# Four-layer graph network with sorted-edge segment sums and residual node updates

A Trainium2 kernel in raw Bass, and a series of changes to it. Each change is traced through the code, then its result is given.

The kernel sorts 50,000 edges by destination and by source into 440 columns of 128 slots, grouped by blocks of 16 node columns, and writes the records to DRAM with indirect DMAs. Each of four layers then runs a node phase over seven chunks of 112 node columns and an edge phase over 55 groups of eight slot columns. In the edge phase the tensor engine sums messages per column in PSUM, the vector engine runs a sum that restarts at each block, and the sync engine stores the running sums and loads back each block's last column. A final update multiplies those sums by a folded weight, applies SiLU and a last matrix, and adds the result to `x`. The engines run from separate instruction streams in one block, and explicit semaphores carry the order between them.

## The inputs

The reference program's inputs, by name, type and shape:

~~~text
x: float32 [100000, 16]
src: int32 [50000]
dst: int32 [50000]
edge_attr_2: float32 [50000, 2]
edge_attr_8: float32 [50000, 8]
edge_weight: float32 [50000]
node_vec1: float32 [100000, 1]
L0_gnn_weight: float32 [16]
L0_gnn_self_loop_weight: float32 []
L1_gnn_weight: float32 [4, 4, 16, 16]
L2_gnn_ln_g_n: float32 [16]
L2_gnn_ln_b_n: float32 [16]
L2_gnn_We_n: float32 [8, 128]
L2_gnn_be_n: float32 [128]
L2_gnn_Wr_n: float32 [16, 8]
L2_gnn_b_n: float32 [8]
L2_gnn_ln_g_r: float32 [16]
L2_gnn_ln_b_r: float32 [16]
L2_gnn_We_r: float32 [8, 128]
L2_gnn_be_r: float32 [128]
L2_gnn_Wr_r: float32 [16, 8]
L2_gnn_b_r: float32 [8]
L3_gnn_W_msg_tp: float32 [16, 8, 16]
L3_gnn_W_msg_lin: float32 [16, 16]
L3_gnn_W_upd_tp: float32 [16, 16, 16]
L3_gnn_W_upd_lin: float32 [16, 16]
~~~

## The kernel

This version passes the check below. Parts that the changes do not touch are left out, as marked.

~~~python
import concourse.bass as bass
from concourse import mybir
from contextlib import ExitStack
P = 128
N, E, D = 100000, 50000, 16
COLS = 784
NPAD = P * COLS
BC = 16
NB = COLS // BC
BW = BC * D
JB = 13
NBS = 4 * JB
JW = JB * 28
CH = 112
NCH = COLS // CH
CW = CH * D
PER = CH // BC
FULL = N // COLS
LAST = N - FULL * COLS
WIDE = FULL // 16 * 16
ET = E // P
REST = E - ET * P
EC = 392
VS, GS = 14, 28
NAT = ET + 1
T = 440
G = 8
GROUPS = T // G
RING = 4
FD, FS = 21, 13
D_EW, D_SRC, D_LO, D_HI, D_REV, D_FWD = 0, 1, 2, 3, 4, 12
S_FWD, S_UV, S_DST, S_LO, S_HI = 0, 8, 10, 11, 12
T2 = 8
A9 = T2 + 1
HALF = 8
ZW = T
EPS = 1e-5
class Steps:
    def __init__(self, eng, sem):
        self.eng, self.sem, self.k = eng, sem, 0
    def did(self, instruction):
        self.k += 1
        instruction.then_inc(self.sem, 1)
    def settle(self):
        self.eng.wait_ge(self.sem, self.k)
def build_gnn(nc, x_in, src_in, dst_in, attr2_in, attr8_in, attr8_rev_in, ew_in, w0_in, slw_in, w1_in,
# ... lines 47 to 50 left out
    ALU, ACT, AX = mybir.AluOpType, mybir.ActivationFunctionType, mybir.AxisListType
    NORM_MSG = float((D * T2) ** -0.5)
    NORM_UPD = float((D * D) ** -0.5)
    NORM_LIN = float(D ** -0.5)
    ctx = ExitStack()
    with ctx:
        def sb(name, shape, dt=f32):
            return ctx.enter_context(nc.sbuf_tensor(name, shape, dt))
        def sem(name):
            return ctx.enter_context(nc.semaphore(name))
        table = nc.dram_tensor("table", (NPAD, D), f32)
        rec_by = [nc.dram_tensor("edges_by_dst", (P * T, FD), f32),
                  nc.dram_tensor("edges_by_src", (P * T, FS), f32)]
        scan = [nc.dram_tensor(f"scan{s}", (P, T * BW), f32) for s in range(2)]
        scan_by_column = nc.dram_tensor("scan_by_column", (P, T * BW), f32)
# ... lines 66 to 100 left out
        def stage(words, dt=f32):
            nonlocal at
            at += words
            ap = x[:, at - words:at]
            return ap.bitcast(dt) if dt != f32 else ap
# ... lines 106 to 109 left out
        OH = h[:, 0:NBS * EC // 2].bitcast(bf16).rearrange("p (j u) -> p j u", j=NBS)
        JG = NBS * GS
# ... lines 112 to 129 left out
        def late(words):
            nonlocal nat_at
            nat_at += words
            return natD[:, nat_at - words:nat_at]
        W1 = late(2048)
        W2 = [late(576), late(576)]
        W3 = late(1024)
        Wroot = [late(P), late(P)]
        Wfin = late(P)
        mlinT, upd = late(P), late(256)
        featT = late(2 * P)
        basis = late(G * D)
        prod = late(2048)
        rootT = late(4 * P)
        rootH = late(2 * P)
        W4 = W1
        uA = prod[:, 0:CW]
        assert nat_at <= NAT * FD, nat_at
        sq2 = natS[:, 0:CW]
        small2 = natS[:, 4096:4096 + 4 * CH]
        outer, outerT = prod[:, 1024:1536], prod[:, 1536:2048]
        wide = [natS[:, i * 1024:(i + 1) * 1024] for i in range(4)]
        sums_in = [work[:, i * 2048:(i + 1) * 2048] for i in range(2)]
        siluT, tC = work[:, 4096:4096 + CW], work[:, 4096 + CW:4096 + 2 * CW]
        tD = natD[:, 2048:2048 + CW]
        halves = [prod[:, i * 512:(i + 1) * 512] for i in range(4)]
        accs = [[prod, work[:, 6144:8192]]] + [[natS[:, i * 2048:(i + 1) * 2048] for i in range(2)]] * 3
        psK = ctx.enter_context(nc.psum_tensor("psK", [P, 2048], f32))
        psX = ctx.enter_context(nc.psum_tensor("psX", [P, 2048], f32))
        psT = psX[:, 0:512]
        psP = [psX[:, 512:1024], psX[:, 1024:1536]]
        psR = psX[:, 1536:2048]
        product_at = psP + [psK[:, 0:512], psK[:, 512:1024]]
        raw = [psR[:, 256 + i * P:256 + (i + 1) * P] for i in range(2)]
        psQ = [psX[:, 0:1024], psX[:, 1024:2048]]
        pre = [ps[:, :].rearrange("p (b c) -> p b c", c=512)[:, :, 0:JW] for ps in (psX, psK)]
        mixb = psK[:, 0:CW]
        means = [psX[:, i * CH:(i + 1) * CH] for i in range(2)]
        sdevs = [psX[:, 512 + i * 512:512 + i * 512 + CH] for i in range(2)]
# ... lines 169 to 210 left out
        def v3(ap, f=D):
            return ap.rearrange("p (u f) -> p u f", f=f)
        def node_rows(t):
            return t.ap().rearrange("(p c) f -> p (c f)", p=P)
        def slots(s):
            return rec_by[s].ap().rearrange("(p t) f -> p (t f)", p=P)
        def at_chunk(t, c):
            return t[:, c * CW:(c + 1) * CW]
        FIELDS = [FD, FS]
        ORDER = [0, 1, 0, 1]
        LO, HI, ROW = [D_LO, S_LO], [D_HI, S_HI], [D_SRC, S_DST]
        def field(l, k, f, n=1):
            F = FIELDS[ORDER[l]]
            return v3(rec[k][:, 0:G * F], F)[:, :, f:f + n]
        def turns(g, n):
            return g // n + 1
        def past(l, k, n):
            return l * ((GROUPS - k + n - 1) // n)
        def fetched(l, g):
            return 16 * (past(l, g % RING, RING) + turns(g, RING))
        def gathered(l, g):
            return 16 * G * (past(l, g % RING, RING) + turns(g, RING))
        def kept_runs(l, g):
            return 16 * (past(l, g % 2, 2) + turns(g, 2))
        MASKS = 12
        CLEARED = 12
        IDS = 16 * 4
        ATTRS = 16 * 8
        SMALL = 16 * 2
        WEIGHTS = 16 * (2 + 8 * 13)
        LATE = 16 * 9
        NATIVE = 16 * NAT
        TWOS = COLS // 8 - GROUPS
        def root_block(g):
            return (2 * g, 2) if g < TWOS else (g + TWOS, 1)
        QUADS = CH // 4
        DEEP = 4
        LAG = DEEP - 1
        PARTS = [(0, 4), (4, 3), (7, 4), (11, 3)]
        def bank_S(c, j):
            return 8 * c + j
        def bank_U(c, j):
            return 8 * c + 4 + j
        def products(q):
            return (wide[q % DEEP].rearrange("p (u k i) -> p u k i", k=D, i=D),
                    halves[q % DEEP].rearrange("p (u k i) -> p u k i", k=D, i=D // 2))
        block = ctx.enter_context(nc.Block())
        @block.sync
        def _(sp):
            def load(o, i, signal):
                sp.dma_start(o, i).then_inc(signal, 16)
            sp.wait_ge(cleared, CLEARED)
            with nc.allow_non_contiguous_dma(reason="the last column of edges and small weights"):
# ... lines 264 to 271 left out
                def empty(s):
                    sp.dma_start(slots(s).rearrange("p (k w) -> p k w", w=ZW),
                                 zeros[:, None, :].to_broadcast([P, FIELDS[s] * T // ZW, ZW]))\
                        .then_inc(zeroed[s], 16)
                empty(0)
                load(w0[:, :], w0_in[None, :].to_broadcast([P, D]), small_in)
                load(slw1[:, :], slw_in[None, :].to_broadcast([P, 1]), small_in)
                sp.wait_ge(unstaged, 1)
                sp.wait_ge(copied, 6)
                for a, b in ((0, WIDE), (WIDE, FULL)):
                    load(x[a:b, :], x_in[a * COLS:b * COLS, :].rearrange("(p c) f -> p (c f)", c=COLS), x_in_sem)
# ... lines 283 to 301 left out
                for l in range(4):
                    s, e = ORDER[l], ed[l]
                    F = FIELDS[s]
                    def fetch(g):
                        sp.dma_start(rec[g % RING][:, 0:G * F], slots(s)[:, g * (G * F):(g + 1) * (G * F)])\
                            .then_inc(rec_in[g % RING], 16)
                    def keep_run(g):
                        sp.wait_ge(e["run"], G * g + G)
                        to = scan_by_column if l == 3 else scan[l % 2]
                        sp.dma_start(to.ap()[:, g * (G * BW):(g + 1) * (G * BW)], accs[l][g % 2])\
                            .then_inc(run_out[g % 2], 16)
                    if l < 2:
                        sp.wait_ge(placed[l], NATIVE)
                    for g in range(RING):
                        fetch(g)
                    if l == 0:
                        for v in range(8):
                            load(mlinT[0:D, D * v:D * v + D], Wmlin_in.rearrange("q h -> h q"), late_in)
                        load(v3(upd[0:D, :]), Wupd_in.rearrange("i h k -> h i k"), late_in)
                    for g in range(GROUPS - RING):
                        sp.wait_ge(e["spread"], g + 1)
                        sp.wait_ge(e["lo"], g + 1)
                        fetch(g + RING)
                        if g:
                            keep_run(g - 1)
                    for g in range(GROUPS - RING - 1, GROUPS):
                        keep_run(g)
                    for g in (GROUPS - 2, GROUPS - 1):
                        sp.wait_ge(run_out[g % 2], kept_runs(l, g))
                    for c in range(NCH):
                        if l < 3:
                            if c >= 2:
                                sp.wait_ge(nd[l + 1]["took" if l else "mixed"], c - 1)
                            to, signal = tin[c % 2], nd[l + 1][f"load{c % 2}"]
                        else:
                            if c >= 2:
                                sp.wait_ge(up["prod"], (c - 1) * QUADS)
                            to, signal = sums_in[c % 2], up[f"load{c % 2}"]
                        whole = scan[l % 2] if l < 3 else scan_by_column
                        for j in range(0, PER):
                            t = sp.value_load(last[s][0:1, bass.ds(j + c * PER, 1)], min_val=0, max_val=T - 1)
                            sp.dma_start(to[:, bass.ds(j * BW, BW)], whole.ap()[:, bass.ds(t * BW, BW)])\
                                .then_inc(signal, 16)
        @block.gpsimd
        def _(pool):
            pool.memset(ident[:, :], 0.0).then_inc(masks, 1)
            pool.memset(lower[:, :], 1.0).then_inc(masks, 1)
            pool.memset(rowmask[:, :], 1.0).then_inc(masks, 1)
            pool.memset(padmask[:, :], 1.0).then_inc(masks, 1)
            pool.memset(allones[:, :], 1.0).then_inc(masks, 1)
            pool.iota(iota1[:, :], pattern=[[1, P]], base=1, channel_multiplier=0,
                      allow_small_or_imprecise_dtypes=True).then_inc(masks, 1)
            pool.iota(iotaT, pattern=[[1, T]], base=0, channel_multiplier=0,
                      allow_small_or_imprecise_dtypes=True).then_inc(masks, 1)
            pool.wait_ge(masks, 4)
            pool.affine_select(out=ident[:, :], in_=ident[:, :], compare_op=ALU.not_equal, fill=1.0, base=0,
# ... lines 358 to 367 left out
            def place(s):
                F, nat = FIELDS[s], (natD, natS)[s]
                pool.wait_ge(zeroed[s], 16)
                pool.wait_ge(copied, 6)
                for v in range(VS):
                    pool.wait_ge(places[s], v + 1)
                    for u in range(v * GS, min(v * GS + GS, NAT)):
                        n = REST if u == ET else P
                        pool.indirect_dma_start(
                            out=rec_by[s].ap(), out_offset=bass.IndirectOffsetOnAxis(ap=pos[s][0:n, u:u + 1], axis=0),
                            in_=nat[0:n, u * F:(u + 1) * F], in_offset=None).then_inc(placed[s], 16)
            place(0)
            for l in range(4):
# ... lines 381 to 384 left out
                for g in range(GROUPS):
                    k = g % RING
                    pool.wait_ge(rec_in[k], fetched(l, g))
                    if g >= RING:
                        pool.wait_ge(used, g - RING + 1)
                    for u in range(G):
                        pool.indirect_dma_start(
# ... lines 392 to 397 left out
            def finish(c):
                xs = x[:, bass.ds(c * CW, CW)]
                pool.wait_ge(up["emptied"], bank_U(c, 3) + 1)
                pool.wait_ge(up["resid"], c + 1)
                nc.gpsimd.tensor_tensor(xs, xs, tC, ALU.add).then_inc(up["done"], 1)
            def update(c, first):
                xs = x[:, bass.ds(c * CW, CW)]
                for q in range(QUADS):
                    if q == 17 and not first:
                        finish(c - 1)
                    if q == 21:
                        nc.gpsimd.tensor_tensor(xs, xs, h[:, bass.ds(c * CW, CW)], ALU.add).then_inc(up["resid"], 1)
                    w, hf = products(q)
                    pool.wait_ge(up["used"], c * QUADS + (q + 1))
                    nc.gpsimd.tensor_tensor(hf, w[:, :, :, 0:8], w[:, :, :, 8:16], ALU.add).then_inc(up["half"], 1)
            update(0, True)
            for c in range(1, NCH):
                update(c, False)
        @block.tensor
        def _(pe):
            pe.wait_ge(masks, MASKS)
            def count(s):
                pe.wait_ge(in_block, s + 1)
                if s:
                    pe.wait_ge(kept, 1)
                for w, ps in ((allones, psX), (lower, psK)):
                    for b in range(4):
                        for v in range(VS):
                            k = nc.tensor.matmul(v3(ps[:, b * 512:b * 512 + JW], GS), w[:, :],
                                                 OH[:, b * JB:(b + 1) * JB, v * GS:(v + 1) * GS],
                                                 start=v == 0, stop=v == VS - 1)
                    k.then_inc(counted, 1)
                pe.wait_ge(places[s], VS)
                nc.tensor.transpose(psK[:, 0:P], first128, ident[:, :]).then_inc(firstT, 1)
                pe.wait_ge(hits, s + 1)
                nc.tensor.matmul(psK[:, 512:512 + T], onesf, hitT, start=True, stop=True).then_inc(firstT, 1)
            count(0)
            count(1)
            pe.wait_ge(kept, 2)
            def spin(n):
                for _ in range(n):
                    nc.tensor.matmul(psT[:, 256:512], ident[:, :], keep[0][:, 0:256], start=True, stop=True)
            for l in range(4):
# ... lines 441 to 450 left out
                def sums_of(q, tiles):
                    par = q % 2
                    for t in tiles:
# ... lines 454 to 460 left out
                        else:
                            k = nc.tensor.matmul(psK[:, o:o + BW], lo, spread[par][:, o:o + BW], start=True, stop=True)
                        k.then_inc(e["summed"], 1)
                def sums(q, half):
                    if half == 0:
                        pe.wait_ge(e["spread"], q + 1)
                        pe.wait_ge(e["lo"], q + 1)
                    if q:
                        pe.wait_ge(e["run"], q * G + (4 * half + 4 - G))
                    sums_of(q, range(4 * half, 4 * half + 4))
                def late_product(g, m):
                    s, row, high, w = parts[m]
                    if g == 1:
                        pe.wait_ge(e["used"], m + 1)
                    elif g > 1:
                        pe.wait_ge(e["run"], (g - 2) * G + 2 * (m - 1))
                    nc.tensor.matmul(psK[:, (m - 2) * 512:(m - 2) * 512 + w.shape[1]],
                                     featT[row:row + high, s * P:(s + 1) * P], w[row:row + high, :],
                                     start=True, stop=True).then_inc(e["prod"], 1)
                def upper_sums(g):
                    pe.wait_ge(e["spread"], g)
                    pe.wait_ge(e["lo"], g)
                    if g > 1:
                        pe.wait_ge(e["run"], (g - 1) * G)
                    sums_of(g - 1, range(4, 8))
                def lower_sums(g):
                    for b in range(2):
                        pe.wait_ge(e["used"], g * n + 3 + b)
                        sums_of(g - 1, (2 * b, 2 * b + 1))
                def product(g, m):
                    s, row, high, w = parts[m]
                    if g:
                        pe.wait_ge(e["used"], (g - 1) * n + (m + 1))
                    nc.tensor.matmul(psP[m % 2][:, 0:w.shape[1]], featT[row:row + high, s * P:(s + 1) * P],
                                     w[row:row + high, :],
                                     start=True, stop=True).then_inc(e["prod"], 1)
                def root_rows(g):
                    pe.wait_ge(root_s["rows"], g + 1)
                    for b in range(root_block(g)[1]):
                        nc.tensor.transpose(psT[:, 256 + b * P:256 + (b + 1) * P], rootH[:, b * P:(b + 1) * P],
                                            ident[:, :])
                def root_products(g):
                    pe.wait_ge(root_s["rowsS"], g + 1)
                    if g:
                        pe.wait_ge(root_s["added"], g)
                    for b in range(root_block(g)[1]):
                        for s in range(2):
                            kk = nc.tensor.matmul(psR[:, b * P:(b + 1) * P],
                                                  rootT[:, (2 * s + b) * P:(2 * s + b + 1) * P],
                                                  Wroot[s], start=s == 0, stop=s == 1)
                    kk.then_inc(root_s["sums"], 1)
                def outer_products(g):
                    pe.wait_ge(e["outer"], g + 1)
# ... lines 514 to 519 left out
                    for m in range(4):
                        a = nc.tensor.matmul(psP[0][:, m * P:(m + 1) * P], outerT[:, m * P:(m + 1) * P], W1[:, 0:P],
                                             start=True, stop=True)
                    a.then_inc(e["prod"], 1)
                for g in range(GROUPS):
                    k = g % RING
# ... lines 526 to 531 left out
                        nc.tensor.transpose(psT[:, (k % 2) * P:(k % 2 + 1) * P], rows[k][:, :], ident[:, :])\
                            .then_inc(e["bandT"], 1)
                        pe.wait_ge(e["bandS"], g + 1)
                        for m in range(2):
                            product(g, m)
                    if l == 2:
                        for m in range(2, 4):
                            late_product(g, m)
                        root_products(g)
                        if g:
                            upper_sums(g)
                            lower_sums(g)
                    elif g:
                        for half in range(2):
                            sums(g - 1, half)
                            if l == 0:
                                spin(4 + 2 * half)
                sums(GROUPS - 1, 0)
                sums(GROUPS - 1, 1)
                if l == 1:
                    pe.wait_ge(late_in, LATE)
                    nc.tensor.matmul(psR[:, 0:256], mlinT[0:D, :], upd[0:D, :], start=True, stop=True)\
                        .then_inc(w4_psum, 1)
                    pe.wait_ge(w4_ready, 1)
            def next_bank(n):
                if n >= 4:
                    pe.wait_ge(up["emptied"], n - 3)
                return (n % 4) * 512
            def silu_rows(c, j):
                pe.wait_ge(up["silu"], 2 * c + (1 + j // 2))
                o = next_bank(bank_S(c, j))
                b0, nb = PARTS[j]
                for b in range(nb):
                    k = nc.tensor.transpose(psK[:, o + b * P:o + (b + 1) * P], tC[:, (b0 + b) * P:(b0 + b + 1) * P],
                                            ident[:, :])
                k.then_inc(up["filled"], 1)
            def step_update(c, j):
                o = next_bank(bank_U(c, j))
                b0, nb = PARTS[j]
                for b in range(nb):
                    k = nc.tensor.matmul(psK[:, o + b * P:o + (b + 1) * P],
                                         siluT[:, (b0 + b) * P:(b0 + b + 1) * P], Wfin, start=True, stop=True)
                k.then_inc(up["filled"], 1)
            def step(c, first):
                for q in range(QUADS):
                    if not first:
                        if q in (1, 2, 6, 7):
                            silu_rows(c - 1, (1, 2, 6, 7).index(q))
                        if q in (9, 10, 12, 13):
                            step_update(c - 1, (9, 10, 12, 13).index(q))
                    if q == 0:
                        pe.wait_ge(up[f"load{c % 2}"], (c // 2 + 1) * (16 * PER))
                    if not first or q >= 2:
                        pe.wait_ge(up["used"], c * QUADS + (q - 1))
                    for j in range(2):
                        b, m = q // 2, 2 * (q % 2) + j
                        two = slice(32 * m, 32 * m + 32)
                        k = nc.tensor.matmul(psQ[q % 2][:, j * 512:(j + 1) * 512], sums_in[c % 2][two, b * P:(b + 1) * P],
                                             W4[two, m * 512:(m + 1) * 512], start=True, stop=True)
                    k.then_inc(up["prod"], 1)
            step(0, True)
            for c in range(1, NCH):
                step(c, False)
            for j in range(4):
                silu_rows(NCH - 1, j)
            for j in range(4):
                step_update(NCH - 1, j)
        @block.scalar
        def _(act):
            S = nc.scalar
            act.wait_ge(attrs_in, ATTRS)
            nd_, ns_ = v3(natD[:, :], FD), v3(natS[:, :], FS)
            S.activation(nd_[:, :, D_REV:D_REV + T2], v3(r8_s, T2)[:, 0:NAT, :], ACT.Copy).then_inc(copied, 1)
            S.activation(nd_[:, :, D_FWD + 1:D_FWD + A9], v3(a8_s, T2)[:, 0:NAT, :], ACT.Copy).then_inc(copied, 1)
            S.activation(nd_[:, :, D_EW], ew_s[:, 0:NAT], ACT.Copy).then_inc(copied, 1)
            S.activation(ns_[:, :, S_FWD:S_FWD + T2], v3(a8_s, T2)[:, 0:NAT, :], ACT.Copy).then_inc(copied, 1)
            S.activation(ns_[:, :, S_UV:S_UV + 2], v3(a2_s, 2)[:, 0:NAT, :], ACT.Copy).then_inc(copied, 1)
            var = small[:, CH:2 * CH]
            total2, sdev2 = small2[:, 2 * CH:3 * CH], small2[:, 3 * CH:4 * CH]
            def square(n, c, which=""):
                act.wait_ge(n["center" + which], c + 1)
                S.activation(sq2 if which else sq[c % 2], at_chunk(h, c), ACT.Square).then_inc(n["square" + which], 1)
            def root(n, c):
                act.wait_ge(n["varsum"], c + 1)
                S.activation(sdevs[c % 2], var, ACT.Sqrt, bias=eps[:, :], scale=1.0 / D).then_inc(n["sdev"], 1)
            def store(n, c):
                act.wait_ge(n["norm"], c + 1)
                act.dma_start(at_chunk(node_rows(table), c), at_chunk(h, c)).then_inc(n["store"], 16)
            def nodes(l):
                n = nd[l]
                def scaled(c):
                    if c:
                        act.wait_ge(n["took"], c)
                    S.activation(mixb, at_chunk(h, c), ACT.Copy, scale=slw1[:, :]).then_inc(n["scaled"], 1)
                def relu(c):
                    act.wait_ge(n["mixed"], c + 1)
                    S.activation(mixb, mixb, ACT.Relu).then_inc(n["relu"], 1)
                if l == 2:
                    def root2(c):
                        act.wait_ge(n["varsum2"], c + 1)
                        S.activation(sdev2, total2, ACT.Sqrt).then_inc(n["sdev"], 1)
                    for c in range(NCH + 2):
# ... lines 634 to 661 left out
                def hat_factors(g):
                    k = g % RING
                    act.wait_ge(rec_in[k], fetched(l, g))
                    hv = hats[g % 2][:, :].rearrange("p (u c n) -> p u c n", c=2, n=4)
                    for m in range(4):
                        a = S.activation(hv[:, :, :, m], field(l, k, S_UV, 2), ACT.Abs, scale=1.5,
                                         bias=hatb[:, m:m + 1])
                    a.then_inc(e["hatsraw"], 1)
                    act.wait_ge(e["hatsraw"], g + 1)
                    S.activation(hats[g % 2][:, :], hats[g % 2][:, :], ACT.Relu, scale=-1.0, bias=one[:, :])\
                        .then_inc(e["hats"], 1)
# ... lines 673 to 683 left out
                def root_rows(g):
                    o, nb = root_block(g)
                    S.activation(rootH[:, 0:nb * P], h[:, o * P:(o + nb) * P], ACT.Copy).then_inc(root_s["rows"], 1)
# ... lines 687 to 745 left out
            HW = CW // 2
            def emptied(n, out, j, scale=1.0):
                act.wait_ge(up["filled"], n + 1)
                b0, nb = PARTS[j]
                o = (n % 4) * 512
                return S.activation(out[:, b0 * P:(b0 + nb) * P], psK[:, o:o + nb * P], ACT.Copy, scale=scale)\
                    .then_inc(up["emptied"], 1)
            def silu(c, half):
                act.wait_ge(up["preact"], 2 * c + (half + 1))
                S.activation(tC[:, half * HW:(half + 1) * HW], tD[:, half * HW:(half + 1) * HW], ACT.Silu,
                             scale=NORM_UPD).then_inc(up["silu"], 1)
            def move(c, j):
                emptied(bank_S(c, j), siluT, j)
            def take_update(c, j):
                emptied(bank_U(c, j), tC, j, NORM_LIN)
            def store_out(c):
                for a, b in ((0, WIDE), (WIDE, FULL)):
                    act.dma_start(out[a * COLS:b * COLS, :].rearrange("(p c) f -> p (c f)", c=COLS)
                                  [:, bass.ds(c * CW, CW)], x[a:b, bass.ds(c * CW, CW)]).then_inc(stored, 16)
            def step(c, first):
                if not first:
                    move(c - 1, 0)
                    move(c - 1, 1)
                    silu(c - 1, 1)
                    move(c - 1, 2)
                    move(c - 1, 3)
                    for j in range(4):
                        take_update(c - 1, j)
                if not first:
                    act.wait_ge(up["done"], c)
                silu(c, 0)
                if not first:
                    store_out(c - 1)
            step(0, True)
            for c in range(1, NCH):
                step(c, False)
            move(NCH - 1, 0)
            move(NCH - 1, 1)
            silu(NCH - 1, 1)
            move(NCH - 1, 2)
            move(NCH - 1, 3)
            act.wait_ge(up["done"], NCH)
            store_out(NCH - 1)
            act.dma_start(out[FULL * COLS:N, :].rearrange("(p c) f -> p (c f)", p=1),
                          x[FULL:FULL + 1, 0:LAST * D]).then_inc(stored, 16)
            act.wait_ge(stored, 16 * (2 * NCH + 1))
        @block.vector
        def _(dve):
            V = nc.vector
            own = Steps(dve, dve_step)
            def clear(t, value=0.0):
                V.memset(t, value).then_inc(cleared, 1)
# ... lines 798 to 813 left out
            def bc(ap, f=D):
                return ap[:, :, None].to_broadcast([P, ap.shape[1], f])
            def keys(s):
                n = ids[s]
                nat, F = (natD, natS)[s], FIELDS[s]
                fields = v3(nat[:, :], F)
                own.did(V.tensor_scalar(ki[0], n, 4, None, ALU.arith_shift_right))
                own.settle()
                own.did(V.tensor_scalar(ki[1], ki[0], 2675.0, None, ALU.mult))
                own.settle()
                own.did(V.tensor_scalar(ki[2], ki[1], 17, None, ALU.arith_shift_right))
                own.settle()
                own.did(V.tensor_scalar(fields[:, :, LO[s]], ki[2][:, 0:NAT], -1.0, -1.0, ALU.mult, ALU.add))
                own.did(V.scalar_tensor_tensor(ki[3], ki[2], -float(COLS), n, ALU.mult, ALU.add))
                own.settle()
                own.did(V.tensor_scalar(ki[5], ki[3], 4, None, ALU.arith_shift_right))
                own.settle()
                own.did(V.tensor_copy(keyb[s], ki[5]))
                own.did(V.scalar_tensor_tensor(fields[:, :, HI[s]], ki[5][:, 0:NAT], -float(BC), ki[3][:, 0:NAT],
                                               ALU.mult, ALU.add))
                own.did(V.tensor_copy(fields[:, :, ROW[s]].bitcast(i32), ids[1 - s][:, 0:NAT]))
                own.settle()
            def sort(s):
                for j in range(NBS):
                    own.did(V.tensor_scalar(OH[:, j, :], keyb[s], float(j), None, ALU.is_equal))
                own.settle()
                V.tensor_tensor(OH[:, :, ET:EC], OH[:, :, ET:EC],
                                padmask[:, None, :].to_broadcast([P, NBS, 2]), ALU.mult).then_inc(in_block, 1)
                A, B, C, I = tiny
                E4 = before_g.rearrange("p (b j g) -> p b j g", b=4, g=GS)
                all4 = psX[:, :].rearrange("p (b c) -> p b c", c=512)[:, :, 0:JW]\
                    .rearrange("p b (j g) -> p b j g", g=GS)
                def b4(t):
                    return t.rearrange("p (b j) -> p b j", b=4)
                dve.wait_ge(counted, 2 * s + 1)
                own.did(V.tensor_reduce(b4(A), all4, AX.X, ALU.add))
                own.settle()
                own.did(V.tensor_scalar(tiny_i, A, 127.0, None, ALU.add))
                own.settle()
                own.did(V.tensor_scalar(last[s][:, :], tiny_i, 7, None, ALU.arith_shift_right))
# ... lines 854 to 867 left out
                for g in range(1, GS):
                    own.did(V.tensor_tensor(E4[:, :, :, g], E4[:, :, :, g - 1], all4[:, :, :, g - 1], ALU.add))
                    own.settle()
                dve.wait_ge(counted, 2 * s + 2)
                own.did(V.tensor_tensor(pre[0],
                                        before_g.rearrange("p (b c) -> p b c", b=4),
                                        pre[1], ALU.add))
                own.settle()
                for v in range(VS):
                    hit = OH[:, :, v * GS:(v + 1) * GS].rearrange("p (b j) g -> p b j g", b=4)
                    now, nxt = [pre[(v + i) % 2].rearrange("p b (j g) -> p b j g", g=GS) for i in range(2)]
                    own.did(V.tensor_tensor(value.rearrange("p (b j g) -> p b j g", b=4, g=GS), hit, now, ALU.mult))
                    if v < VS - 1:
                        own.did(V.tensor_tensor(nxt, hit, now, ALU.add))
                    own.settle()
                    with nc.allow_low_precision(reason="one whole number below 2**24 and zeros"):
                        own.did(V.tensor_reduce(posi[0], value.rearrange("p (j g) -> p g j", g=GS), AX.X, ALU.add))
                    own.settle()
                    own.did(V.tensor_scalar(posi[1], posi[0], 127, None, ALU.bitwise_and))
                    own.did(V.tensor_scalar(posi[2], posi[0], 7, None, ALU.arith_shift_right))
                    own.settle()
                    V.scalar_tensor_tensor(pos[s][:, v * GS:(v + 1) * GS], posi[1], float(T), posi[2],
                                           ALU.mult, ALU.add).then_inc(places[s], 1)
                dve.wait_ge(masks, MASKS)
                dve.wait_ge(firstT, 2 * s + 1)
                own.did(V.tensor_copy(first_col, psK[:, 0:1]))
                own.settle()
                V.tensor_scalar(hitT, iotaT, first_col, None, ALU.is_equal).then_inc(hits, 1)
                dve.wait_ge(firstT, 2 * s + 2)
                V.tensor_scalar(keep[s][:, :], psK[:, 512:512 + T], -1.0, 1.0, ALU.mult, ALU.add).then_inc(kept, 1)
            var = small[:, CH:2 * CH]
            mean2, floor2, total2, sdev2 = [small2[:, i * CH:(i + 1) * CH] for i in range(4)]
            def load_wait(n, c):
                dve.wait_ge(n[f"load{c % 2}"], 16 * PER * (c // 2 + 1))
            def mean_of(t, m):
                own.did(V.tensor_reduce(m, v3(t), AX.X, ALU.add))
            def center(t, m, c, done):
                V.scalar_tensor_tensor(v3(at_chunk(h, c)), bc(m), -1.0 / D, v3(t), ALU.mult, ALU.add).then_inc(done, 1)
            def nodes(l):
                n = nd[l]
                if l == 2:
                    return nodes_twice(n)
                def mix(c):
                    load_wait(n, c)
                    dve.wait_ge(n["scaled"], c + 1)
                    V.tensor_tensor(mixb, mixb, tin[c % 2], ALU.add).then_inc(n["mixed"], 1)
                if l == 0:
                    dve.wait_ge(x_in_sem, 16 * 4)
                for c in range(NCH + 1):
# ... lines 917 to 935 left out
                    if c:
# ... lines 937 to 939 left out
                        own.settle()
                        V.scalar_tensor_tensor(v3(hs), v3(hs), 0.0, bc(sdev), ALU.max, ALU.mult).then_inc(n["norm"], 1)
            def nodes_twice(n):
                for c in range(NCH + 2):
# ... lines 944 to 976 left out
            def edges(l):
                s, e = ORDER[l], ed[l]
                acc = accs[l]
                def columns(g):
                    dve.wait_ge(rec_in[g % RING], fetched(l, g))
                    own.did(V.tensor_tensor(v3(at_hi[g % 2][:, :], BC), iota16[:, None, :].to_broadcast([P, G, BC]),
                                            field(l, g % RING, HI[s]).to_broadcast([P, G, BC]), ALU.is_equal))
                def spread_out(g):
                    par = g % 2
                    V.tensor_tensor(spread[par].rearrange("p (u c f) -> p u c f", c=BC, f=D),
                                    v3(at_hi[par][:, :], BC)[:, :, :, None].to_broadcast([P, G, BC, D]),
                                    v3(raw[par])[:, :, None, :].to_broadcast([P, G, BC, D]), ALU.mult)\
                        .then_inc(e["spread"], 1)
# ... lines 990 to 1005 left out
                def hat_of(k, coordinate):
                    return hats[k % 2][:, :].rearrange("p (u c n) -> p u c n", c=2, n=4)[:, :, coordinate, :]
                def outer_rows(g):
                    k = g % RING
                    dve.wait_ge(e["hats"], g + 1)
                    dve.wait_ge(gath[k], gathered(l, g))
                    V.tensor_tensor(outer.rearrange("p (u b i) -> p u b i", b=4, i=D),
                                    v3(rows[k][:, :])[:, :, None, :].to_broadcast([P, G, 4, D]),
                                    hat_of(k, 1)[:, :, :, None].to_broadcast([P, G, 4, D]), ALU.mult)\
                        .then_inc(e["outer"], 1)
                def messages(g):
# ... lines 1017 to 1037 left out
                    elif l == 2:
                        columns(g)
                        for m in range(4):
# ... lines 1041 to 1043 left out
                            V.tensor_tensor(prod[:, m * 288:(m + 1) * 288]
                                            .rearrange("p (u o t) -> p u o t", o=HALF, t=A9),
                                            product_at[m][:, 0:288].rearrange("p (u o t) -> p u o t", o=HALF, t=A9),
                                            at.to_broadcast([P, 4, HALF, A9]), ALU.mult).then_inc(e["used"], 1)
                        dve.wait_ge(e["used"], g * 4 + 4)
                        dve.wait_ge(root_s["sums"], g + 1)
                        for side in range(2):
                            own.did(V.tensor_reduce(v3(raw[par])[:, :, side * HALF:(side + 1) * HALF],
                                                    prod[:, side * 576:(side + 1) * 576]
                                                    .rearrange("p (u o t) -> p u o t", o=HALF, t=A9), AX.X, ALU.add))
                    else:
                        columns(g)
                        for m in range(2):
                            dve.wait_ge(e["prod"], g * 2 + (m + 1))
                            V.tensor_tensor(prod[:, m * 512:(m + 1) * 512].rearrange("p (u h j) -> p u h j", h=D, j=T2),
                                            psP[m % 2].rearrange("p (u h j) -> p u h j", h=D, j=T2),
                                            field(l, k, S_FWD, T2)[:, 4 * m:4 * m + 4, None, :]
                                            .to_broadcast([P, 4, D, T2]), ALU.mult).then_inc(e["used"], 1)
                        dve.wait_ge(e["used"], g * 2 + 2)
                        V.tensor_reduce(v3(basis), prod[:, 0:1024].rearrange("p (u h j) -> p u h j", h=D, j=T2),
                                        AX.X, ALU.add).then_inc(e["preact"], 1)
                def root(g):
                    o, nb = root_block(g)
                    xs = x[:, o * P:(o + nb) * P]
                    dve.wait_ge(root_s["sums"], g + 1)
                    V.tensor_tensor(xs, xs, psR[:, 0:nb * P], ALU.add).then_inc(root_s["added"], 1)
                    dve.wait_ge(root_s["added"], g + 1)
                    V.tensor_tensor(v3(xs), v3(xs), bias16[:, None, :].to_broadcast([P, nb * 8, D]), ALU.add)
# ... lines 1072 to 1083 left out
                    own.settle()
                    spread_out(g)
                    if l != 3 and g:
                        run(g - 1)
                    if l == 2:
                        root(g)
                run(GROUPS - 1)
            dve.wait_ge(masks, MASKS)
            own.did(V.tensor_scalar(iota16[:, :], iota1[:, 0:BC], -1.0, None, ALU.add))
            dve.wait_ge(cleared, CLEARED)
            dve.wait_ge(ids_in, IDS)
            keys(0)
            keys(1)
            V.sem_inc(unstaged, 1)
            V.sem_inc(copied, 1)
            sort(0)
            sort(1)
            dve.wait_ge(small_in, SMALL)
            own.did(V.tensor_scalar_add(slw1[:, :], slw1[:, :], 1.0))
            own.settle()
            dve.wait_ge(kept, 2)
            for s in range(2):
                dve.wait_ge(zeroed[s], 16)
            for l in range(4):
                nodes(l)
                if l == 2:
                    dve.wait_ge(w4_psum, 1)
# ... lines 1111 to 1115 left out
            def halved(c, q):
                dve.wait_ge(up["half"], c * QUADS + (q + 1))
                k = V.tensor_reduce(v3(tD[:, 64 * q:64 * q + 64]), products(q)[1], AX.X, ALU.add)
                if (q + 1) % (QUADS // 2) == 0:
                    k.then_inc(up["preact"], 1)
            def update(c, first):
                for q in range(QUADS):
                    dve.wait_ge(up["prod"], c * QUADS + (q + 1))
                    V.tensor_tensor(products(q)[0], psQ[q % 2].rearrange("p (u k i) -> p u k i", k=D, i=D),
                                    v3(h[:, bass.ds(c * CW + 64 * q, 64)])[:, :, None, :].to_broadcast([P, 4, D, D]),
                                    ALU.mult).then_inc(up["used"], 1)
                    if q >= LAG:
                        if q == LAG and not first:
# ... lines 1129 to 1147 left out
_INS = ["x", "src", "dst", "edge_attr_2", "edge_attr_8", "edge_attr_8_reversed", "edge_weight", "L0_gnn_weight",
# ... lines 1149 to 1152 left out
def kernel(**inputs):
# ... lines 1154 to 1160 left out
    for name in _INS:
# ... lines 1162 to 1164 left out
        args.append(nc.dram_tensor(f"in_{name}_dram", a.shape, _mybir.dt.from_np(a.dtype), kind="ExternalInput").ap())
    out = nc.dram_tensor("out_0_dram", (N, D), _mybir.dt.float32, kind="ExternalOutput").ap()
# ... lines 1167 to 1170 left out
~~~

## The check

Each version is built for the chip and then run in the instruction-level simulator with its race detector on. The run must end, and the outputs must be finite and agree with the reference within bounds. A version can fail by a data race (a PSUM bank conflict among them), a semaphore race, a deadlock, NaN or inf, wrong values, a read of memory that it has not written, or a refusal by the build. The simulator fills memory that was never written with NaN and refuses most reads of bytes that still belong to an earlier tile.

## Change 1, to the kernel above

This one passes the check and is taken as given; a later change starts from it.

~~~diff
--- before.py
+++ after.py
@@ -145,7 +145,7 @@
         W4 = W1
         uA = prod[:, 0:CW]
         assert nat_at <= NAT * FD, nat_at
-        sq2 = natS[:, 0:CW]
+        sq2 = work[:, 7168:7168 + CW]
         small2 = natS[:, 4096:4096 + 4 * CH]
         outer, outerT = prod[:, 1024:1536], prod[:, 1536:2048]
         wide = [natS[:, i * 1024:(i + 1) * 1024] for i in range(4)]
@@ -153,7 +153,8 @@
         siluT, tC = work[:, 4096:4096 + CW], work[:, 4096 + CW:4096 + 2 * CW]
         tD = natD[:, 2048:2048 + CW]
         halves = [prod[:, i * 512:(i + 1) * 512] for i in range(4)]
-        accs = [[prod, work[:, 6144:8192]]] + [[natS[:, i * 2048:(i + 1) * 2048] for i in range(2)]] * 3
+        in_natS = [natS[:, i * 2048:(i + 1) * 2048] for i in range(2)]
+        accs = [[prod, work[:, 6144:8192]], in_natS, in_natS, [work[:, 7168:9216], in_natS[1]]]
         psK = ctx.enter_context(nc.psum_tensor("psK", [P, 2048], f32))
         psX = ctx.enter_context(nc.psum_tensor("psX", [P, 2048], f32))
         psT = psX[:, 0:512]
@@ -417,11 +418,12 @@
         def _(pe):
             pe.wait_ge(masks, MASKS)
             def count(s):
-                pe.wait_ge(in_block, s + 1)
                 if s:
                     pe.wait_ge(kept, 1)
                 for w, ps in ((allones, psX), (lower, psK)):
                     for b in range(4):
+                        if w is allones:
+                            pe.wait_ge(in_block, 4 * s + (b + 1))
                         for v in range(VS):
                             k = nc.tensor.matmul(v3(ps[:, b * 512:b * 512 + JW], GS), w[:, :],
                                                  OH[:, b * JB:(b + 1) * JB, v * GS:(v + 1) * GS],
@@ -585,7 +587,7 @@
                         pe.wait_ge(up["used"], c * QUADS + (q - 1))
                     for j in range(2):
                         b, m = q // 2, 2 * (q % 2) + j
-                        two = slice(32 * m, 32 * m + 32)
+                        two = slice(0, P)
                         k = nc.tensor.matmul(psQ[q % 2][:, j * 512:(j + 1) * 512], sums_in[c % 2][two, b * P:(b + 1) * P],
                                              W4[two, m * 512:(m + 1) * 512], start=True, stop=True)
                     k.then_inc(up["prod"], 1)
@@ -776,6 +778,8 @@
                 silu(c, 0)
                 if not first:
                     store_out(c - 1)
+            for g in (GROUPS - 2, GROUPS - 1):
+                act.wait_ge(run_out[g % 2], kept_runs(3, g))
             step(0, True)
             for c in range(1, NCH):
                 step(c, False)
@@ -834,11 +838,17 @@
                 own.did(V.tensor_copy(fields[:, :, ROW[s]].bitcast(i32), ids[1 - s][:, 0:NAT]))
                 own.settle()
             def sort(s):
-                for j in range(NBS):
-                    own.did(V.tensor_scalar(OH[:, j, :], keyb[s], float(j), None, ALU.is_equal))
-                own.settle()
-                V.tensor_tensor(OH[:, :, ET:EC], OH[:, :, ET:EC],
-                                padmask[:, None, :].to_broadcast([P, NBS, 2]), ALU.mult).then_inc(in_block, 1)
+                for b in range(4):
+                    own_rows = slice(b * JB, (b + 1) * JB)
+                    for j in range(b * JB, (b + 1) * JB):
+                        own.did(V.tensor_scalar(OH[:, j, :], keyb[s], float(j), None, ALU.is_equal))
+                    own.settle()
+                    V.tensor_tensor(OH[:, own_rows, ET:EC], OH[:, own_rows, ET:EC],
+                                    padmask[:, None, :].to_broadcast([P, JB, 2]), ALU.mult).then_inc(in_block, 1)
+                if s == 0:
+                    keys(1)
+                    V.sem_inc(unstaged, 1)
+                    V.sem_inc(copied, 1)
                 A, B, C, I = tiny
                 E4 = before_g.rearrange("p (b j g) -> p b j g", b=4, g=GS)
                 all4 = psX[:, :].rearrange("p (b c) -> p b c", c=512)[:, :, 0:JW]\
@@ -877,8 +887,6 @@
                     hit = OH[:, :, v * GS:(v + 1) * GS].rearrange("p (b j) g -> p b j g", b=4)
                     now, nxt = [pre[(v + i) % 2].rearrange("p b (j g) -> p b j g", g=GS) for i in range(2)]
                     own.did(V.tensor_tensor(value.rearrange("p (b j g) -> p b j g", b=4, g=GS), hit, now, ALU.mult))
-                    if v < VS - 1:
-                        own.did(V.tensor_tensor(nxt, hit, now, ALU.add))
                     own.settle()
                     with nc.allow_low_precision(reason="one whole number below 2**24 and zeros"):
                         own.did(V.tensor_reduce(posi[0], value.rearrange("p (j g) -> p g j", g=GS), AX.X, ALU.add))
@@ -888,6 +896,9 @@
                     own.settle()
                     V.scalar_tensor_tensor(pos[s][:, v * GS:(v + 1) * GS], posi[1], float(T), posi[2],
                                            ALU.mult, ALU.add).then_inc(places[s], 1)
+                    if v < VS - 1:
+                        own.did(V.tensor_tensor(nxt, hit, now, ALU.add))
+                        own.settle()
                 dve.wait_ge(masks, MASKS)
                 dve.wait_ge(firstT, 2 * s + 1)
                 own.did(V.tensor_copy(first_col, psK[:, 0:1]))
@@ -1093,9 +1104,6 @@
             dve.wait_ge(cleared, CLEARED)
             dve.wait_ge(ids_in, IDS)
             keys(0)
-            keys(1)
-            V.sem_inc(unstaged, 1)
-            V.sem_inc(copied, 1)
             sort(0)
             sort(1)
             dve.wait_ge(small_in, SMALL)
~~~

## Change 2, on top of change 1

This one passes the check and is taken as given; later changes start from it.

~~~diff
--- before.py
+++ after.py
@@ -325,11 +325,10 @@
                         fetch(g + RING)
                         if g:
                             keep_run(g - 1)
-                    for g in range(GROUPS - RING - 1, GROUPS):
-                        keep_run(g)
-                    for g in (GROUPS - 2, GROUPS - 1):
-                        sp.wait_ge(run_out[g % 2], kept_runs(l, g))
-                    for c in range(NCH):
+                    def runs_out(g):
+                        for q in (g - 1, g):
+                            sp.wait_ge(run_out[q % 2], kept_runs(l, q))
+                    def block_sums(c):
                         if l < 3:
                             if c >= 2:
                                 sp.wait_ge(nd[l + 1]["took" if l else "mixed"], c - 1)
@@ -343,6 +342,14 @@
                             t = sp.value_load(last[s][0:1, bass.ds(j + c * PER, 1)], min_val=0, max_val=T - 1)
                             sp.dma_start(to[:, bass.ds(j * BW, BW)], whole.ap()[:, bass.ds(t * BW, BW)])\
                                 .then_inc(signal, 16)
+                    for g in range(GROUPS - RING - 1, GROUPS - 1):
+                        keep_run(g)
+                    sp.wait_ge(e["summed"], GROUPS * G)
+                    for c in range(NCH):
+                        if c == 1:
+                            keep_run(GROUPS - 1)
+                        runs_out(max(GROUPS - 2, (T - 1 - (NB - PER * (c + 1))) // G))
+                        block_sums(c)
         @block.gpsimd
         def _(pool):
             pool.memset(ident[:, :], 0.0).then_inc(masks, 1)
~~~

## Change 3, on top of change 2

~~~diff
--- before.py
+++ after.py
@@ -550,11 +550,11 @@
                         if g:
                             upper_sums(g)
                             lower_sums(g)
+                            spin(4)
                     elif g:
                         for half in range(2):
                             sums(g - 1, half)
-                            if l == 0:
-                                spin(4 + 2 * half)
+                            spin(2 + half if l else 4 + 2 * half)
                 sums(GROUPS - 1, 0)
                 sums(GROUPS - 1, 1)
                 if l == 1:
~~~

The change adds `spin` matmuls to layers 1, 2 and 3, in every group after the first. Two things are to be checked: whether the `root_rows` transposes in `psT[:, 256:512]` have been copied to `rootT` before the layer-2 `spin` overwrites them, and whether `psT[:, 256:512]` holds nothing still to be read when `spin` runs in layers 1 and 3.

In layer 2 `root_rows(g)` transposes into `psT[:, 256:512]`, and `root_products(g)` waits for `root_s["rowsS"]` at `g + 1` before it reads the SBUF copy `rootT`. `spin(4)` stands behind `root_products(g)`, `upper_sums(g)` and `lower_sums(g)` on the tensor engine, whose matmuls start and complete in program order. The band transpose in the same bank is also done with, since `pe.wait_ge(e["bandS"], g + 1)` precedes `product(g, 0)`.

In layer 3 the band transposes fill `psT[:, 0:256]`, and the same `bandS` wait stands before the products and so before the spins. In layer 1 `outer_products(g)` waits for `bandS` at `g + 1` and closes with four matmuls on `outerT`, which lies in SBUF, so the transposes that feed it have left PSUM by then. From the band transpose on, the group body calls only products, root products, sums and spins. `outer_products(g)` therefore precedes `sums(g - 1, half)` and the spins behind it, and nothing in those columns is still to be read.

Verdict: it passes the check.

Result: the version passed the check.

## Change 4, on top of change 2

~~~diff
--- before.py
+++ after.py
@@ -550,6 +550,7 @@
                         if g:
                             upper_sums(g)
                             lower_sums(g)
+                            spin(4)
                     elif g:
                         for half in range(2):
                             sums(g - 1, half)
@@ -594,7 +595,7 @@
                         pe.wait_ge(up["used"], c * QUADS + (q - 1))
                     for j in range(2):
                         b, m = q // 2, 2 * (q % 2) + j
-                        two = slice(0, P)
+                        two = slice(32 * m, 32 * m + 32)
                         k = nc.tensor.matmul(psQ[q % 2][:, j * 512:(j + 1) * 512], sums_in[c % 2][two, b * P:(b + 1) * P],
                                              W4[two, m * 512:(m + 1) * 512], start=True, stop=True)
                     k.then_inc(up["prod"], 1)
~~~

The change adds `spin(4)` after `lower_sums(g)` in layer 2 and returns the final products to 32-row slices of `sums_in` and `W4`. Two things are to be checked: whether the `root_rows` transposes in `psT[:, 256:512]` have been copied to `rootT` before `spin` overwrites them, and whether the 32-row slices carry every contribution that each product needs.

`root_rows(g)` writes one or two transposes from `psT[:, 256:]` on. `root_products(g)` waits for `root_s["rowsS"]` at `g + 1` before its matmuls read `rootT`, the SBUF copy. On the tensor engine the new `spin(4)` follows `root_products(g)`, `upper_sums(g)` and `lower_sums(g)`. The other half of that bank, the band transpose, was closed by `pe.wait_ge(e["bandS"], g + 1)` before `product(g, 0)`. The next group's transposes are issued behind the spin, and matmuls complete in program order.

`mlinT` repeats `Wmlin` eight times, so `psR[:, 0:256]` has eight 16-row copies of the folded weight, one for each of 8 node columns in 128 rows. `W4` has 2048 = 8 x 256 columns, and `W4[two, m * 512:(m + 1) * 512]` takes two of them. Rows `32 * m` to `32 * m + 31` of `sums_in` are the 2 x 16 values of those two node columns, so no contribution is missing. Tile `m` always writes `psX` columns from `512 * m`, one bank per row tile, so two row tiles never share a bank.

Verdict: it passes the check.

Result: the version passed the check.

## Change 5, on top of change 2

~~~diff
--- before.py
+++ after.py
@@ -550,11 +550,12 @@
                         if g:
                             upper_sums(g)
                             lower_sums(g)
-                    elif g:
+                        spin(4)
+                    else:
                         for half in range(2):
-                            sums(g - 1, half)
-                            if l == 0:
-                                spin(4 + 2 * half)
+                            if g:
+                                sums(g - 1, half)
+                            spin(4 + 2 * half if l == 0 else 2 + half)
                 sums(GROUPS - 1, 0)
                 sums(GROUPS - 1, 1)
                 if l == 1:
~~~

The change adds `spin` matmuls to layers 1, 2 and 3 and runs `spin` in every layer's first group too. Two things are to be checked: whether first-group `spin` writes to `psT[:, 256:512]` stay clear of the node phase's and `sort`'s use of `psX`, and whether later groups' transposes in `psT[:, 256:512]` have been copied out before `spin` overwrites them.

`spin` writes `psX[:, 256:512]` through `psT`, and its matmuls carry no `then_inc`. `sort` is finished by then, because `pe.wait_ge(kept, 2)` stands before the layer loop. The node phase keeps `means` in `psX[:, 0:224]`, where `mean_of` makes the vector engine reduce. Columns 0:512 are one 2 KiB bank.

In layer 0 `accs[0][0]` is `prod`, the buffer that the product path fills, so that path does not serve this layer. Its sums are tied to the vector engine by `pe.wait_ge(e["spread"], q + 1)` in `sums(0, 0)`, reached at `g` = 1. The new `else:` runs `spin(4)` and `spin(6)` at `g` = 0, ahead of that wait. Meanwhile the vector engine has raised `kept` to 2 and enters `nodes(0)`; it last waited for the tensor engine at `firstT` 4. The reduce into `psX[:, 0:112]` and the ten matmuls are unordered in one bank, a collision by the Trainium skill's PSUM page even on different bytes.

Later groups' transposes are covered by the `bandS` waits in layers 1, 2 and 3 and, for the `root_rows` transposes of layer 2, by the `rowsS` wait; in layer 1 the `bandS` wait stands ahead of the closing matmuls of `outer_products(g)` on the SBUF copy. Layer 0's first group is where the order is missing.

Verdict: it fails with a data race.

Result: the version failed with a data race.

~~~text
PsumBankConflict: PSUM bank conflict (core 0): DVE WRITE(psX) and the earlier PE WRITE(psX) both use PSUM bank 4, partitions 0-31, and nothing orders them: the earlier instruction is PE instruction #237 and engine DVE is only synchronized with PE instructions through #228. Two engines may not access one 2048-byte PSUM bank within the same 32-partition quadrant at the same time, reads included and whether or not their bytes overlap (here partitions 0-127 on PE and 0-127 on DVE): the bank is one single-ported RAM per partition and the hardware does not arbitrate. On trn2 the NEFF runs to completion and NRT reports TRAINIUM_NC_ERROR_TYPE_PSUM_COLLISION (NRT_EXEC_COMPLETED_WITH_ERR, code 1004), a colliding read can return corrupted data and a colliding Activation or DVE write is mostly dropped; measured for every pairing of a PE write, an Activation read or write and a DVE read or write in one block, clean across quadrants and across banks. Order the two with a semaphore wait, or put them on different banks. (neuron-cc's scheduler fences such pairs, in a pass concourse does not run; Tile serializes the accesses to each PSUM bank.)
[cut]
~~~
